# A change to a kernel

A Trainium2 kernel in Tile for eight cores. Each change is traced through the code before it is run; then its result is given, and at the end why.

## The inputs

From the reference program:

~~~python
kernel_name = 'mk_adaln_d1_jaxref_r8_3c0ce7'
~~~

The reference program's inputs, by name, type and shape, before any split over the cores:

~~~text
L0_attn_hidden_states: bfloat16 [1, 2048, 256]
L0_attn_in_proj_w: bfloat16 [1024, 256]
L0_attn_conv_w: bfloat16 [512, 1, 4]
L0_attn_conv_b: bfloat16 [512]
L0_attn_x_proj_w: bfloat16 [160, 512]
L0_attn_dt_proj_w: bfloat16 [512, 128]
L0_attn_dt_proj_b: bfloat16 [512]
L0_attn_A_log: bfloat16 [512, 16]
L0_attn_D: bfloat16 [512]
L0_attn_out_proj_w: bfloat16 [256, 512]
L0_ffn_gate_w: bfloat16 [64, 256]
L0_ffn_gu_w: bfloat16 [64, 128, 256]
L0_ffn_dp_w: bfloat16 [64, 256, 64]
L0_ffn_sh_gate_w: bfloat16 [64, 256]
L0_ffn_sh_up_w: bfloat16 [64, 256]
L0_ffn_sh_down_w: bfloat16 [256, 64]
L0_ffn_sh_gate1_w: bfloat16 [1, 256]
L0_c: bfloat16 [1, 256]
L0_wmod: bfloat16 [256, 1536]
~~~

## The kernel

This version passes the check below.

~~~python
import concourse.bass as bass
from concourse import mybir
from contextlib import ExitStack
F = mybir.ActivationFunctionType
A = mybir.AluOpType
AX = mybir.AxisListType
f32 = mybir.dt.float32
bf = mybir.dt.bfloat16
hf = mybir.dt.float16
NCH = 4
CH = 512
YS = 1024.0
LA = 8
PLAN = {18.5: [0], 19: [0], 19.5: [0], 20: [0], 20.5: [0], 21: [0], 22: [0], 22.5: [0], 23: [0], 23.5: [0], 24: [0], 24.5: [0],
        25: [0], 25.5: [0], 26: [0], 26.5: [0], 27: [0], 27.5: [0], 28: [0], 29: [0], 30: [0], 30.5: [1], 31: [0], 31.5: [1], 32: [0, 1], 32.5: [1]}
TAIL = [0, 0, 0, 0, 0, 0] + [1] * 12 + [2, 1] * 6
def input_shard_spec():
    X = ("core_a", "core_b", "hbm")
    return {
        "L0_ffn_gu_w": (X, None, None),
        "L0_ffn_dp_w": (X, None, None),
        "L0_attn_A_log": (X, None),
        "L0_attn_D": (X,),
    }
def kernel(tc, ins, outs):
    nc = tc.nc
    out = outs[0]
    v, s, g_, pe = nc.vector, nc.scalar, nc.gpsimd, nc.tensor
    x_in = ins["L0_attn_hidden_states"]
    pid = nc.partition_id()
    with ExitStack() as st:
        cst = st.enter_context(tc.sbuf_pool(name="cst", bufs=1))
        dram = st.enter_context(tc.tile_pool(name="dram", bufs=1, space=bass.MemoryType.DRAM))
        sp = st.enter_context(tc.sbuf_pool(name="sc", bufs=3))
        ap_ = st.enter_context(tc.sbuf_pool(name="ap", bufs=LA + 1))
        bp = st.enter_context(tc.sbuf_pool(name="bp", bufs=4))
        hp = st.enter_context(tc.sbuf_pool(name="hp", bufs=10))
        dtep = st.enter_context(tc.sbuf_pool(name="dtep", bufs=2))
        fw = st.enter_context(tc.sbuf_pool(name="fw", bufs=1))
        frx = ExitStack()
        fr = frx.enter_context(tc.sbuf_pool(name="fr", bufs=1))
        def T(shape, dt, name):
            return cst.tile(shape, dt, name=name)
        def FT(shape, dt, name):
            return fr.tile(shape, dt, name=name)
        wgu = [T([128, 8, 2, 512], bf, "wgu%d" % p) for p in range(2)]
        wdn = T([128, 8, 4, 256], bf, "wdn")
        dt_r = T([64, 8, 256], hf, "dt_r")
        us_r = T([64, 8, 256], hf, "us_r")
        sg_r = T([64, 8, 256], hf, "sg_r")
        Bb = T([128, 8, 256], hf, "Bb")
        Cb = T([128, 8, 256], hf, "Cb")
        y_r = [T([64, 8, 64], hf, "y_r%d" % c) for c in range(NCH)]
        NB = [128, 64, 64]
        o_r = [dram.tile([NB[b], 8, 256], bf, name="o_r%d" % b) for b in range(3)]
        sh_outs = [w[:] for w in wgu] + [wdn[:], dt_r[:], us_r[:], sg_r[:], Bb[:], Cb[:]] + [y[:] for y in y_r] + [o[:] for o in o_r]
        st.enter_context(tc.manual_schedule())
        xt = FT([128, 2, 256], bf, "xt")
        nc.sync.dma_start(out=xt[:], in_=x_in[0, bass.ds(pid * 256, 256), :].rearrange("(i p) h -> p i h", p=128))
        xh = FT([4, 256], bf, "xh")
        nc.sync.dma_start(out=xh[:], in_=x_in[0, bass.ds((pid * 256 + 2044) % 2048, 4), :])
        c_t = FT([128, 2], bf, "c_t")
        nc.scalar.dma_start(out=c_t[:], in_=ins["L0_c"][:, :].rearrange("o (k p) -> p (o k)", p=128))
        wmod = FT([128, 2, 1536], bf, "wmod")
        wmv = ins["L0_wmod"][:, :].rearrange("(k p) m -> p k m", p=128)
        nc.scalar.dma_start(out=wmod[:, :, 0:512], in_=wmv[:, :, 0:512])
        ipw = FT([128, 2, 4, 256], bf, "ipw")
        nc.sync.dma_start(out=ipw[:], in_=ins["L0_attn_in_proj_w"][:, :].rearrange("(t p m) h -> p t m h", t=2, m=4))
        xw = ins["L0_attn_x_proj_w"]
        xpw = FT([128, 512], bf, "xpw")
        nc.sync.dma_start(out=xpw[:], in_=xw[0:128, :])
        xpb = FT([32, 512], bf, "xpb")
        nc.sync.dma_start(out=xpb[:], in_=xw[128:160, :])
        dpw = FT([128, 4, 128], bf, "dpw")
        nc.sync.dma_start(out=dpw[:], in_=ins["L0_attn_dt_proj_w"][:, :].rearrange("(p m) r -> p m r", m=4))
        nc.sync.dma_start(out=wmod[:, :, 512:1536], in_=wmv[:, :, 512:1536])
        gun = fw.tile([128, 4, 2, 256], bf, name="gun")
        guv = ins["L0_ffn_gu_w"][:, :, :].rearrange("(p e) (t i) h -> t e i p h", e=2, t=2)
        for t in range(2):
            for e in range(2):
                nc.sync.dma_start(out=gun[64 * e:64 * e + 64, :, t, :], in_=guv[t, e])
        dpn = fw.tile([128, 2, 8, 64], bf, name="dpn")
        for m in range(2):
            nc.sync.dma_start(out=dpn[:, m], in_=ins["L0_ffn_dp_w"][:, 128 * m:128 * m + 128, :].rearrange("e p i -> p e i"))
        opw = fw.tile([128, 2, 512], bf, name="opw")
        nc.sync.dma_start(out=opw[:], in_=ins["L0_attn_out_proj_w"][:, :].rearrange("(m p) c -> p m c", p=128))
        xb = T([128, 3, 256], bf, "xb")
        xv = x_in[0, :, :].rearrange("(c r j) f -> r j c f", c=4, r=8)
        for h in range(2):
            nc.sync.dma_start(out=xb[64 * h:64 * h + 64, 0:1, :], in_=xv[bass.ds(pid, 1), :, h:h + 1, :].squeeze(0))
            nc.sync.dma_start(out=xb[64 * h:64 * h + 64, 1:3, :], in_=xv[bass.ds(pid, 1), :, 2:4, :].squeeze(0))
        idf = T([128, 128], f32, "idf")
        g_.memset(idf[:], 0.0)
        mhalf = T([128, 4], f32, "mhalf")
        g_.memset(mhalf[:], -0.5)
        g_.affine_select(out=idf[:], in_=idf[:], compare_op=A.not_equal, fill=1.0, base=0, pattern=[[-1, 128]], channel_multiplier=1)
        cw = FT([128, 4, 4], bf, "cw")
        g_.dma_start(out=cw[:], in_=ins["L0_attn_conv_w"][:, 0, :].rearrange("(p m) k -> p m k", m=4))
        wz = FT([128, 512], bf, "wz")
        v.memset(wz[:], 0.0)
        dum = FT([128, 1], f32, "dum")
        s.activation(dum[:], mhalf[:, 0:1], F.Silu)
        idb = T([128, 128], bf, "idb")
        v.tensor_copy(idb[:], idf[:])
        idh = T([128, 128], hf, "idh")
        v.tensor_copy(idh[:], idf[:])
        cbr = FT([128, 2, 4], bf, "cbr")
        g_.dma_start(out=cbr[:, 0, :], in_=ins["L0_attn_conv_b"][:].rearrange("(p m) -> p m", m=4))
        g_.dma_start(out=cbr[:, 1, :], in_=ins["L0_attn_dt_proj_b"][:].rearrange("(p m) -> p m", m=4))
        selbc = FT([32, 256], bf, "selbc")
        g_.tensor_copy(selbc[:].rearrange("k (q d n) -> k q d n", q=2, d=8),
                       idb[0:32, 0:32].rearrange("k (q n) -> k q n", q=2).unsqueeze(2).broadcast_to([32, 2, 8, 16]))
        msk = T([128, 8], f32, "msk")
        g_.memset(msk[:, 0:1], 0.0)
        g_.memset(msk[:, 1:8], 1.0)
        mv = FT([128, 3, 2], f32, "mv")
        g_.memset(mv[:], 1.0)
        on1 = T([64, 1], hf, "on1")
        g_.memset(on1[:], 1.0)
        cbf = FT([128, 2, 4], f32, "cbf")
        g_.tensor_copy(cbf[:], cbr[:])
        zr = T([128, 120], bf, "zr")
        g_.memset(zr[:], 0.0)
        al = FT([64, 16], bf, "al")
        g_.dma_start(out=al[:], in_=ins["L0_attn_A_log"][:, :])
        cc = st.enter_context(tc.collective(replica_groups=[list(range(8))], shared_outs=sh_outs, sems=16))
        sems = list(cc.sems)
        def xch(dst, src, **kw):
            sm = sems.pop(0)
            inc = cc.remote_dma_broadcast_einops(dst, src, remote_sem=sm, **kw)
            cc.wait_inc(sm, inc, acquire=[dst])
        PAT = "R (S a) b c -> S (a b) R c"
        AG = "R p f -> S p R f"
        fps = ExitStack()
        pp = fps.enter_context(tc.psum_pool(name="ps0", bufs=1))
        ppt = fps.enter_context(tc.psum_pool(name="pst", bufs=2))
        ppf = fps.enter_context(tc.psum_pool(name="psf", bufs=4))
        def trans(srcs, idn=idb):
            p = ppt.tile([128, 1024], bf, name="ptr")
            o = 0
            for a, M, K in srcs:
                pe.transpose(p[0:M, o:o + K], a, idn[0:K, 0:K])
                o += K
            return p
        def fp():
            return ppf.tile([128, 512], f32, name="pf")
        pw0 = fp()
        def warm(n):
            for i in range(n):
                pe.matmul(pw0[:], wz[:, 0:128], wz[:], start=True, stop=True)
        warm(16)
        st6 = FT([128, 3, 6], f32, "st6")
        for i in range(2):
            v.bn_stats(st6[:, i, :], xt[:, i, :])
        v.bn_stats(st6[0:4, 2, :], xh[:])
        for i in range(2):
            v.bn_aggr(mv[:, i, :], st6[:, i, :])
        v.bn_aggr(mv[0:4, 2, :], st6[0:4, 2, :])
        scf = FT([128, 2], f32, "scf")
        s.activation(scf[:], c_t[:], F.Silu)
        sc3 = FT([128, 2, 3], bf, "sc3")
        r1 = FT([128, 2], f32, "r1")
        r2 = FT([128, 2], f32, "r2")
        ve = FT([128, 3], f32, "ve")
        v.tensor_copy(sc3[:, :, 0], scf[:])
        v.tensor_scalar(ve[:], mv[:, :, 1], 1e-5, None, A.add)
        rs = FT([128, 3], f32, "rs")
        g_.tensor_tensor(rs[:], ve[:], mhalf[:, 0:3], A.pow)
        v.tensor_tensor(r1[:], scf[:], sc3[:, :, 0], A.subtract)
        v.tensor_copy(sc3[:, :, 1], r1[:])
        v.tensor_tensor(r2[:], r1[:], sc3[:, :, 1], A.subtract)
        v.tensor_copy(sc3[:, :, 2], r2[:])
        cdg = FT([128, 4, 4, 128], bf, "cdg")
        g_.affine_select(out=cdg[:].rearrange("p m k c -> p (m k) c"), in_=cw[:].rearrange("p m k -> p (m k)").unsqueeze(2).broadcast_to([128, 16, 128]),
                         compare_op=A.is_equal, fill=0.0, base=0, pattern=[[0, 16], [-1, 128]], channel_multiplier=1)
        sel = T([64, 1024], hf, "sel")
        g_.affine_select(out=sel[:].rearrange("k (m n) -> k m n", n=16), in_=on1[:].unsqueeze(2).broadcast_to([64, 64, 16]),
                         compare_op=A.is_equal, fill=0.0, base=0, pattern=[[-1, 64], [0, 16]], channel_multiplier=1)
        dD = FT([64, 1], bf, "dD")
        g_.dma_start(out=dD[:], in_=ins["L0_attn_D"][:].unsqueeze(1))
        gwn = fw.tile([65, 256], bf, name="gwn")
        g_.dma_start(out=gwn[0:64, :], in_=ins["L0_ffn_gate_w"][:, :])
        g_.dma_start(out=gwn[64:65, :], in_=ins["L0_ffn_sh_gate1_w"][:, :])
        shn = fw.tile([128, 256], bf, name="shn")
        g_.dma_start(out=shn[0:64, :], in_=ins["L0_ffn_sh_gate_w"][:, :])
        g_.dma_start(out=shn[64:128, :], in_=ins["L0_ffn_sh_up_w"][:, :])
        sdn = fw.tile([128, 2, 64], bf, name="sdn")
        g_.dma_start(out=sdn[:], in_=ins["L0_ffn_sh_down_w"][:, :].rearrange("(m p) i -> p m i", p=128))
        mod = T([128, 6, 2], f32, "mod")
        modf = mod[:].rearrange("p a b -> p (a b)")
        def mods(lo, hi):
            pm = pp.tile([128, 8, 3], f32, name="pm")
            for m in range(lo, hi):
                for k in range(2):
                    pe.matmul(pm[:, m - lo, :], wmod[:, k, 128 * m:128 * m + 128], sc3[:, k, :], start=(k == 0), stop=(k == 1))
            v.tensor_reduce(modf[:, lo:hi], pm[:, 0:hi - lo, :], axis=AX.X, op=A.add)
        ipT = FT([128, 2, 2, 512], bf, "ipT")
        pi = [trans([(ipw[:, t, m, 128 * k:128 * k + 128], 128, 128) for k in range(2) for m in range(4)]) for t in range(2)]
        s.copy(ipT[:, 0].rearrange("p k m -> p (k m)"), pi[0][:])
        xn = FT([128, 2, 256], hf, "xn")
        xnh = FT([4, 256], hf, "xnh")
        for i in range(2):
            v.tensor_scalar(xn[:, i, :], xt[:, i, :], mv[:, i, 0:1], rs[:, i:i + 1], A.subtract, A.mult)
        mods(0, 4)
        ca1 = FT([128, 2], f32, "ca1")
        v.tensor_scalar(ca1[:], mod[:, 1, :], 1.0, None, A.add)
        v.tensor_scalar(xnh[:], xh[:], mv[0:4, 2, 0:1], rs[0:4, 2:3], A.subtract, A.mult)
        pT = pp.tile([128, 2, 264], hf, name="pT")
        hT = FT([128, 2, 260], hf, "hT")
        for k in range(2):
            for i in range(2):
                pe.transpose(pT[:, k, 4 + 128 * i:132 + 128 * i], xn[:, i, 128 * k:128 * k + 128], idh[:])
        for k in range(2):
            pe.transpose(pT[:, k, 260:264], xnh[:, 128 * k:128 * k + 128], idh[0:4, 0:4])
        for k in range(2):
            v.tensor_scalar(hT[:, k, 4:260], pT[:, k, 4:260], ca1[:, k:k + 1], mod[:, 0, k:k + 1], A.mult, A.add)
        hh = FT([128, 2, 4], f32, "hh")
        for k in range(2):
            v.tensor_scalar(hh[:, k, :], pT[:, k, 260:264], ca1[:, k:k + 1], mod[:, 0, k:k + 1], A.mult, A.add)
        v.tensor_scalar(hT[:, :, 0:4], hh[:], msk[:, bass.ds(pid, 1)], None, A.mult)
        s.copy(ipT[:, 1].rearrange("p k m -> p (k m)"), pi[1][:])
        xpv = xpw[:].rearrange("r (p m) -> r m p", m=4)
        xbv = xpb[:].rearrange("r (p m) -> r m p", m=4)
        xpT = FT([128, 4, 128], bf, "xpT")
        xbT = FT([128, 4, 256], bf, "xbT")
        dtT = FT([128, 512], bf, "dtT")
        px_ = trans([(xpv[:, m, :], 128, 128) for m in range(4)] + [(dpw[:, m, :], 128, 128) for m in range(4)])
        warm(2)
        uu = FT([128, 4, 260], hf, "uu")
        for m in range(4):
            p = fp()
            for k in range(2):
                pe.matmul(p[:, 0:256], ipT[:, 0, k, 128 * m:128 * m + 128], hT[:, k, 4:260], start=(k == 0), stop=(k == 1))
            for k in range(2):
                pe.matmul(p[:, 256:260], ipT[:, 0, k, 128 * m:128 * m + 128], hT[:, k, 0:4], start=(k == 0), stop=(k == 1))
            if m % 2:
                s.copy(uu[:, m, 4:260], p[:, 0:256])
                s.copy(uu[:, m, 0:4], p[:, 256:260])
            else:
                v.tensor_copy(uu[:, m, 4:260], p[:, 0:256])
                v.tensor_copy(uu[:, m, 0:4], p[:, 256:260])
        v.tensor_copy(xpT[:].rearrange("p a b -> p (a b)"), px_[:, 0:512])
        v.tensor_copy(dtT[:], px_[:, 512:1024])
        pbs = []
        for h in range(2):
            pb = fp()
            for m in (2 * h, 2 * h + 1):
                pe.matmul(pb[:, 256 * (m % 2):256 * (m % 2) + 256], xbv[:, m, :], selbc[:], start=True, stop=True)
            v.tensor_copy(xbT[:, 2 * h:2 * h + 2, :].rearrange("p a b -> p (a b)"), pb[:])
        us = FT([128, 4, 256], hf, "us")
        sg = FT([128, 4, 256], hf, "sg")
        dt = FT([128, 4, 256], hf, "dt")
        for h in range(2):
            p = fp()
            for mm in range(2):
                m = 2 * h + mm
                for k in range(2):
                    pe.matmul(p[:, 256 * mm:256 * mm + 256], ipT[:, 1, k, 128 * m:128 * m + 128], hT[:, k, 4:260], start=(k == 0), stop=(k == 1))
            s.activation(sg[:, 2 * h:2 * h + 2, :].rearrange("p m t -> p (m t)"), p[:], F.Silu)
        for m in range(4):
            p = fp()
            for k in range(4):
                pe.matmul(p[:, 0:256], cdg[:, m, k, :], uu[:, m, k + 1:k + 257], start=(k == 0), stop=(k == 3))
            s.activation(us[:, m, :], p[:, 0:256], F.Silu, bias=cbf[:, 0, m:m + 1])
        xch(us_r[:], us[:], rearrange=PAT)
        px = fp()
        for k in range(4):
            pe.matmul(px[:, 0:256], xpT[:, k, :], us[:, k, :], start=(k == 0), stop=(k == 3))
        dtr = FT([128, 256], hf, "dtr")
        v.tensor_copy(dtr[:], px[:, 0:256])
        pbc = fp()
        Bl = FT([128, 256], hf, "Bl")
        Cl = FT([128, 256], hf, "Cl")
        for q in range(2):
            for k in range(4):
                pe.matmul(pbc[:, 256 * q:256 * q + 256], xbT[:, k, 128 * q:128 * q + 128], us[:, k, :], start=(k == 0), stop=(k == 3))
        for m in range(4):
            p = fp()
            pe.matmul(p[:, 0:256], dtT[:, 128 * m:128 * m + 128], dtr[:], start=True, stop=True)
            s.activation(dt[:, m, :], p[:, 0:256], F.Softplus, bias=cbf[:, 1, m:m + 1])
        v.tensor_scalar(Bl[:], pbc[:, 0:256], 1.0 / 32.0, None, A.mult)
        xch(Bb[:], Bl[:], repeat=AG)
        xch(dt_r[:], dt[:], rearrange=PAT)
        v.tensor_scalar(Cl[:], pbc[:, 256:512], 1.0 / 32.0, None, A.mult)
        xch(Cb[:], Cl[:], repeat=AG)
        xch(sg_r[:], sg[:], rearrange=PAT)
        r0 = FT([128, 8], f32, "r0")
        v.tensor_reduce(r0[:], idf[:].rearrange("p (d n) -> p d n", n=16), axis=AX.X, op=A.add)
        v.tensor_copy(zr[:, 56:64], r0[:])
        mn = FT([128, 16], f32, "mn")
        v.tensor_reduce(mn[:], idf[:].rearrange("p (d n) -> p n d", n=16), axis=AX.X, op=A.add)
        stk = T([128, 64], f32, "stk")
        v.tensor_tensor(stk[:], idf[:, 0:64], idf[:, 64:128], A.add)
        alh = FT([64, 16], hf, "alh")
        v.tensor_copy(alh[:], al[:])
        pA = pp.tile([128, 8, 16], f32, name="pm")
        for g in range(8):
            pe.matmul(pA[:, g, :], sel[:, 128 * g:128 * g + 128], alh[:], start=True, stop=True)
        am = FT([128, 8, 16], f32, "am")
        v.tensor_tensor(am[:], pA[:], mn[:].unsqueeze(1).broadcast_to([128, 8, 16]), A.mult)
        alc = FT([128, 8], f32, "alc")
        v.tensor_reduce(alc[:], am[:], axis=AX.X, op=A.add)
        ae = FT([128, 8], f32, "ae")
        s.activation(ae[:], alc[:], F.Exp)
        Acol = T([128, 8], f32, "Acol")
        v.tensor_scalar(Acol[:], ae[:], -1.0, None, A.mult)
        dDf = FT([64, 1], f32, "dDf")
        v.tensor_copy(dDf[:], dD[:])
        dgD = T([64, 64], bf, "dgD")
        v.tensor_scalar(dgD[:], idb[0:64, 0:64], dDf[:], 1.0 / YS, A.mult, A.mult)
        ogu = [T([128, 2, 512], bf, "ogu%d" % h) for h in range(2)]
        for h in range(2):
            p = trans([(gun[:, 2 * h + p_, t, 128 * k:128 * k + 128], 128, 128) for p_ in range(2) for t in range(2) for k in range(2)])
            (s.copy if h else v.tensor_copy)(ogu[h][:].rearrange("p a b -> p (a b)"), p[:])
        mods(4, 12)
        cb1 = T([128, 2], f32, "cb1")
        v.tensor_scalar(cb1[:], mod[:, 4, :], 1.0, None, A.add)
        gab = []
        for i, q in enumerate((2, 5)):
            t1 = FT([128, 2], f32, "gt1%d" % i)
            t2 = FT([128, 2], f32, "gt2%d" % i)
            gg = T([128, 2], f32, "gg%d" % i)
            v.scalar_tensor_tensor(t1[:], mod[:, q, :], -1.0, mod[:, q, :], A.mult, A.max)
            v.tensor_scalar(t2[:], mod[:, q, :], 0.0, 2.0, A.is_ge, A.mult)
            v.tensor_scalar(t1[:], t1[:], 0.25, None, A.max)
            v.scalar_tensor_tensor(gg[:], t2[:], -1.0, t1[:], A.add, A.mult)
            gab.append(gg)
        ga, gb = gab
        fps.close()
        Bf = Bb[:].rearrange("p r t -> p (r t)")
        Cf = Cb[:].rearrange("p r t -> p (r t)")
        dtf = dt_r[:].rearrange("p r t -> p (r t)")
        usf = us_r[:].rearrange("p r t -> p (r t)")
        sgf = sg_r[:].rearrange("p r t -> p (r t)")
        frx.close()
        sx = ExitStack()
        mo = st.enter_context(tc.sbuf_pool(name="mo", bufs=1))
        mo2 = st.enter_context(tc.sbuf_pool(name="mo2", bufs=2))
        ppm = st.enter_context(tc.psum_pool(name="psm", bufs=1))
        ppg = st.enter_context(tc.psum_pool(name="psg", bufs=3))
        ppd = st.enter_context(tc.psum_pool(name="psd", bufs=2))
        ppy = st.enter_context(tc.psum_pool(name="psy", bufs=1))
        dtu_r = cst.tile([64, 2048], hf, name="dtu_r")
        dte, aq, bq, hq, py = {}, {}, {}, {}, {}
        def mul_dtu(t0, t1):
            v.tensor_tensor(dtu_r[:, t0:t1], dtf[:, t0:t1], usf[:, t0:t1], A.mult)
        def load_dte(c):
            t0 = c * CH
            t = dtep.tile([128, 8, CH], hf, name="dte")
            for g in range(8):
                nc.sync.dma_start(out=t[:, g, :], in_=dtu_r[8 * g:8 * g + 8, t0:t0 + CH].unsqueeze(1).broadcast_to([8, 16, CH]))
            dte[c] = t
        def exp_u(i):
            c, g = divmod(i, 8)
            pd = ppd.tile([128, CH], f32, name="pd")
            pe.matmul(pd[:], sel[:, 128 * g:128 * g + 128], dtf[:, c * CH:(c + 1) * CH], start=True, stop=True)
            aq[i] = ap_.tile([128, CH], f32, name="a")
            s.activation(aq[i][:], pd[:], F.Exp, scale=Acol[:, g:g + 1])
        def b_u(i):
            c, g = divmod(i, 8)
            bq[i] = bp.tile([128, CH], hf, name="b")
            g_.tensor_tensor(bq[i][:], dte[c][:, g, :], Bf[:, c * CH:(c + 1) * CH], A.mult)
        def sc_u(i):
            c, g = divmod(i, 8)
            t0, t1 = c * CH, (c + 1) * CH
            hq[i] = hp.tile([128, CH], hf, name="h")
            v.tensor_tensor_scan(hq[i][:], aq.pop(i)[:], bq.pop(i)[:], 0.0 if c == 0 else hq[i - 8][:, CH - 1:CH], A.mult, A.add)
        def c_u(i):
            c, g = divmod(i, 8)
            t0, t1 = c * CH, (c + 1) * CH
            if g == 0:
                py[c] = ppy.tile([64, CH], f32, name="py")
                pe.matmul(py[c][:], dgD[:], usf[:, t0:t1], start=True, stop=False)
            hc = sp.tile([128, CH], hf, name="hc")
            v.tensor_tensor(hc[:], hq[i][:], Cf[:, t0:t1], A.mult)
            pe.matmul(py[c][:], zr[:, 56 - 8 * g:120 - 8 * g], hc[:], start=False, stop=(g == 7))
        def y_u(c):
            yg = mo2.tile([64, CH], hf, name="yg")
            v.tensor_tensor(yg[:], py[c][:], sgf[:, c * CH:(c + 1) * CH], A.mult)
            xch(y_r[c][:], yg[:], rearrange="R p (S j) -> S p R j")
        def trans2(srcs):
            p = ppg.tile([128, 1024], bf, name="pg")
            o = 0
            for a, M, K in srcs:
                pe.transpose(p[0:M, o:o + K], a, idb[0:K, 0:K])
                o += K
            return p
        odn = T([128, 4, 256], bf, "odn")
        woT = T([64, 8, 256], bf, "woT")
        gwT = T([128, 2, 65], f32, "gwT")
        shT = T([128, 2, 128], bf, "shT")
        sdT = T([64, 256], bf, "sdT")
        def prep():
            dpg = fw.tile([128, 2, 512], bf, name="dpg")
            for m in range(2):
                v.tensor_scalar(dpg[:, m, :], dpn[:, m].rearrange("p e i -> p (e i)"), gb[:, m:m + 1], None, A.mult)
            yield
            p = trans2([(dpg[:, m, 128 * p_:128 * p_ + 128], 128, 128) for p_ in range(4) for m in range(2)])
            s.copy(odn[:].rearrange("p a b -> p (a b)"), p[:])
            yield
            og = fw.tile([128, 2, 512], bf, name="og")
            for m in range(2):
                v.tensor_scalar(og[:, m, :], opw[:, m, :], ga[:, m:m + 1], None, A.mult)
            yield
            for h in range(2):
                yield
                p = trans2([(og[:, m, 64 * R:64 * R + 64], 64, 128) for R in range(4 * h, 4 * h + 4) for m in range(2)])
                s.copy(woT[:, 4 * h:4 * h + 4, :].rearrange("p r h -> p (r h)"), p[0:64, :])
            yield
            p = ppg.tile([128, 1024], bf, name="pg")
            for k in range(2):
                pe.transpose(p[:, 66 * k:66 * k + 65], gwn[:, 128 * k:128 * k + 128], idb[0:65, 0:65])
                pe.transpose(p[:, 256 + 128 * k:384 + 128 * k], shn[:, 128 * k:128 * k + 128], idb[:])
            for k in range(2):
                s.copy(gwT[:, k, :], p[:, 66 * k:66 * k + 65])
            s.copy(shT[:].rearrange("p k m -> p (k m)"), p[:, 256:512])
            yield
            sdg = fw.tile([128, 2, 64], bf, name="sdg")
            for m in range(2):
                v.tensor_scalar(sdg[:, m, :], sdn[:, m, :], gb[:, m:m + 1], None, A.mult)
            p = trans2([(sdg[:, m, :], 64, 128) for m in range(2)])
            s.copy(sdT[:], p[0:64, 0:256])
            yield
        def back(b, silu):
            big = b == 0
            po = ppm.tile([128, 256], f32, name="po")
            for R in range(8):
                for h in range(2):
                    pe.matmul(po[64 * h:64 * h + 64, :], y_r[h if big else b + 1][:, R, :], woT[:, R, :], start=(R == 0), stop=(R == 7))
            x1 = mo2.tile([128, 256], f32, name="x1")
            v.scalar_tensor_tensor(x1[:], po[:], YS, xb[:, b, :], A.mult, A.add)
            yield
            s6 = mo.tile([128, 6], f32, name="s6")
            v.bn_stats(s6[:], x1[:])
            yield
            m2 = mo.tile([128, 2], f32, name="m2")
            v.bn_aggr(m2[:], s6[:])
            yield
            ve = mo.tile([128, 1], f32, name="ve2")
            v.tensor_scalar(ve[:], m2[:, 1:2], 1e-5, None, A.add)
            r = mo.tile([128, 1], f32, name="r2_")
            g_.tensor_tensor(r[:], ve[:], mhalf[:, 0:1], A.pow)
            yield
            xn2 = mo.tile([128, 256], f32, name="xn2")
            v.tensor_scalar(xn2[:], x1[:], m2[:, 0:1], r[:], A.subtract, A.mult)
            pt = ppm.tile([128, 2, 128], f32, name="po")
            for k in range(2):
                pe.transpose(pt[:, k, :], xn2[:, 128 * k:128 * k + 128], idf[:])
            h2f = mo.tile([128, 2, 128], f32, name="h2f")
            h2 = mo2.tile([128, 2, 128], hf, name="h2")
            for k in range(2):
                s.activation(h2f[:, k, :], pt[:, k, :], F.Identity, bias=mod[:, 3, k:k + 1], scale=cb1[:, k:k + 1])
            g_.tensor_copy(h2[:], h2f[:])
            yield
            pl = ppm.tile([128, 65], f32, name="po")
            for k in range(2):
                pe.matmul(pl[:], h2f[:, k, :], gwT[:, k, :], start=(k == 0), stop=(k == 1))
            m8 = mo.tile([128, 8], f32, name="m8")
            v.max(m8[:], pl[:, 0:64])
            yield
            nm = mo.tile([128, 1], f32, name="nm")
            v.tensor_scalar(nm[:], m8[:, 0:1], -1.0, None, A.mult)
            rp = mo.tile([128, 64], f32, name="rp")
            v.match_replace(rp[:], m8[:], pl[:, 0:64], -3.0e38)
            yield
            mk = mo.tile([128, 64], f32, name="mk")
            v.tensor_tensor(mk[:], rp[:], pl[:, 0:64], A.not_equal)
            th = mo.tile([128, 1], f32, name="th")
            s.activation(th[:], pl[:, 64:65], F.Tanh, scale=0.5)
            ex = mo.tile([128, 64], f32, name="ex")
            s.activation(ex[:], pl[:, 0:64], F.Exp, bias=nm[:])
            yield
            em = mo.tile([128, 64], f32, name="em")
            sm = mo.tile([128, 1], f32, name="sm")
            v.scalar_tensor_tensor(em[:], ex[:], 1.0, mk[:], A.mult, A.mult, accum_out=sm[:])
            yield
            ri = mo.tile([128, 1], f32, name="ri")
            v.reciprocal(ri[:], sm[:])
            wsc = 1.0 if silu else 0.5
            sgt = mo2.tile([128, 1], f32, name="sgt")
            v.tensor_scalar(sgt[:], th[:], 1.0, 0.5 * wsc, A.add, A.mult)
            yield
            W2 = mo2.tile([128, 4, 8, 2], hf, name="W2")
            if big:
                v.tensor_scalar(W2[:], em[:].rearrange("t (r p e) -> t p r e", p=4, e=2), ri[:], wsc, A.mult, A.mult)
            else:
                for h in range(2):
                    hs = slice(64 * h, 64 * h + 64)
                    v.tensor_scalar(W2[hs, :, 0:4, :], em[hs, 32 * h:32 * h + 32].rearrange("t (r p e) -> t p r e", p=4, e=2), ri[hs, :], wsc, A.mult, A.mult)
            yield
            nq = 8 if big else 4
            def gu(q, t):
                pg = ppg.tile([128, 512], f32, name="pg")
                p_, r0_ = (q // 2, 4 * (q % 2)) if big else (q, 0)
                for k in range(2):
                    o = 256 * t + 128 * k
                    if big:
                        pe.matmul(pg[:], h2[:, k, :], wgu[p_ // 2][:, r0_:r0_ + 4, p_ % 2, o:o + 128], start=(k == 0), stop=(k == 1))
                    else:
                        for h in range(2):
                            pe.matmul(pg[64 * h:64 * h + 64, :], h2[:, k, 64 * h:64 * h + 64], wgu[p_ // 2][:, 4 * h:4 * h + 4, p_ % 2, o:o + 128], start=(k == 0), stop=(k == 1))
                return pg
            psh = ppm.tile([128, 128], f32, name="po")
            for k in range(2):
                pe.matmul(psh[:], h2[:, k, :], shT[:, k, :], start=(k == 0), stop=(k == 1))
            S = mo.tile([128, 8, 512], hf, name="S")
            ssh = mo.tile([128, 64], hf, name="ssh")
            if silu:
                s.activation(ssh[:], psh[:, 0:64], F.Silu)
            else:
                s.activation(ssh[:], psh[:, 0:64], F.Tanh, scale=0.5)
            ush = mo.tile([128, 64], hf, name="ush")
            s.copy(ush[:], psh[:, 64:128])
            if not silu:
                gsh = mo.tile([128, 64], hf, name="gsh")
                v.scalar_tensor_tensor(gsh[:], ssh[:], 1.0, psh[:, 0:64], A.add, A.mult)
                ssh = gsh
            tsh = mo.tile([128, 64], bf, name="tsh")
            if silu:
                for q in range(nq):
                    pg = gu(q, 0)
                    s.activation(S[:, q, :], pg[:], F.Silu)
                    if q % 2:
                        yield "silu"
            v.scalar_tensor_tensor(tsh[:], ush[:], sgt[:], ssh[:], A.mult, A.mult)
            pst = ppm.tile([64, 128], bf, name="po")
            pe.transpose(pst[:], tsh[:], idb[:])
            tshT = mo.tile([64, 128], bf, name="tshT")
            s.copy(tshT[:], pst[:])
            pout = ppm.tile([128, 256], f32, name="pout")
            pe.matmul(pout[0:128 if big else 64, :], tshT[:, 0:128 if big else 64], sdT[:], start=True, stop=False)
            yield
            pend = []
            def down(q, tT):
                p_, r0_ = (q // 2, 4 * (q % 2)) if big else (q, 0)
                for r_ in range(4):
                    if big:
                        pe.matmul(pout[:], tT[:, r_, :], wdn[:, r0_ + r_, p_, :], start=False, stop=(q == nq - 1 and r_ == 3))
                    else:
                        for h in range(2):
                            pe.matmul(pout[64 * h:64 * h + 64, :], tT[:, r_, 64 * h:64 * h + 64], wdn[:, 4 * h + r_, p_, :],
                                      start=(h == 1 and q == 0 and r_ == 0), stop=(q == nq - 1 and r_ == 3))
            def mid(q, sw, u16):
                t2 = mo2.tile([128, 512], bf, name="t2")
                v.tensor_tensor(t2[:], sw[:], u16[:], A.mult)
                pt2 = ppg.tile([128, 4, 128], bf, name="pg")
                for r_ in range(4):
                    pe.transpose(pt2[:, r_, :], t2[:, 128 * r_:128 * r_ + 128], idb[:])
                tT = mo2.tile([128, 4, 128], bf, name="tT")
                (v.tensor_copy if not silu or q % 2 else s.copy)(tT[:], pt2[:])
                return tT
            m_, d_ = None, None
            for q in range(nq + 2):
                if q < nq:
                    if silu:
                        sq = S[:, q, :]
                    else:
                        pg = gu(q, 0)
                        tq = mo2.tile([128, 512], hf, name="tq")
                        s.activation(tq[:], pg[:], F.Tanh, scale=0.5)
                        s_ = mo2.tile([128, 512], hf, name="s_")
                        v.scalar_tensor_tensor(s_[:], tq[:], 1.0, pg[:], A.add, A.mult)
                        sq = s_[:]
                    pu = gu(q, 1)
                    u16 = mo2.tile([128, 512], hf, name="u16")
                    s.copy(u16[:], pu[:])
                    Wq = (W2[:, q // 2, 4 * (q % 2):4 * (q % 2) + 4, :] if big else W2[:, q, 0:4, :]).rearrange("p r e -> p (r e)")
                    sw = mo2.tile([128, 512], hf, name="sw")
                    g_.tensor_tensor(sw[:].rearrange("p (e i) -> p e i", i=64), sq.rearrange("p (e i) -> p e i", i=64),
                                     Wq.unsqueeze(2).broadcast_to([128, 8, 64]), A.mult)
                nd = None
                if m_ is not None:
                    nd = (m_[0], mid(*m_))
                if d_ is not None:
                    down(*d_)
                d_ = nd
                m_ = (q, sw, u16) if q < nq else None
                yield
            ob = mo2.tile([128, 256], bf, name="ob")
            if big:
                v.tensor_tensor(ob[:], pout[:], x1[:], A.add)
                src = ob[:]
            else:
                of = mo.tile([128, 256], f32, name="of")
                v.scalar_tensor_tensor(of[:], x1[:], 0.5, pout[:], A.mult, A.add)
                pf = ppm.tile([64, 256], f32, name="po")
                pe.matmul(pf[:], stk[:], of[:], start=True, stop=True)
                v.tensor_copy(ob[0:64, :], pf[:])
                src = ob[0:64, :]
            xch(o_r[b][:], src, repeat=AG)
            if big:
                for h in range(2):
                    nc.sync.dma_start(out=out[0, 512 * h:512 * h + 512, :].rearrange("(r j) f -> j r f", r=8), in_=o_r[b][64 * h:64 * h + 64])
            else:
                nc.sync.dma_start(out=out[0, 512 + 512 * b:1024 + 512 * b, :].rearrange("(r j) f -> j r f", r=8), in_=o_r[b][:])
        mul_dtu(0, CH)
        load_dte(0)
        mul_dtu(CH, 4 * CH)
        load_dte(1)
        ne = nb = 0
        gens = {}
        hold = False
        pg_ = prep()
        def step(b):
            if b not in gens:
                gens[b] = back(b, b == 0)
            return next(gens[b], None) == "silu"
        for i in range(33):
            while ne < min(32, i + LA) and not hold:
                exp_u(ne)
                ne += 1
            while nb < min(32, i + 2):
                b_u(nb)
                nb += 1
            if i < 32:
                sc_u(i)
            for b in PLAN.get(i, ()):
                hold = step(b)
            if i:
                c_u(i - 1)
                if i % 8 == 0:
                    y_u(i // 8 - 1)
            if i == 1:
                xch(wgu[0][:].rearrange("p r a b -> p r (a b)"), ogu[0][:].rearrange("p a b -> p (a b)"), repeat=AG)
            elif i == 3:
                xch(wgu[1][:].rearrange("p r a b -> p r (a b)"), ogu[1][:].rearrange("p a b -> p (a b)"), repeat=AG)
            elif i == 9:
                xch(wdn[:].rearrange("p r a b -> p r (a b)"), odn[:].rearrange("p a b -> p (a b)"), repeat=AG)
            if 1 <= i < 9:
                next(pg_, None)
            if i in (8, 16):
                load_dte(i // 8 + 1)
            for b in PLAN.get(i + 0.5, ()):
                hold = step(b)
        for b in TAIL:
            step(b)
        for b in range(3):
            for _ in gens[b]:
                pass
~~~

## The check

Each version is built for the chip and then run in the instruction-level simulator with its race detector on. The run must end, and the outputs must be finite and agree with the reference within bounds. A version can fail by a data race, a semaphore race, a deadlock, NaN or inf, wrong values, a read of memory that it has not written, or a refusal by the build. The simulator fills memory that was never written with NaN and refuses most reads of bytes that still belong to an earlier tile. Tile gives a tile its slot at its first write; tiles of one tag take their slots in the order in which the code first writes them, while other ready work may be reordered; a deadlock over slots is found when the kernel is built. The race detector takes semaphore waits and drains, with what follows from them, as order. Queue order serves between TensorE's matmuls and transposes, except in the row-tile case below; on another engine it does not order a compute instruction's write after an earlier compute instruction's read, whatever the distance. It also counts as data races, when nothing orders them, two engines on one PSUM bank and 32-partition quadrant, reads included; two matmuls from different row tiles of one tiling mode into one bank and quadrant; and two Pool instructions in which different Q7 cores both read or both write the same 16 partitions, the cores being counted from each operand's start partition. A wait on an engine's compute instruction covers its earlier compute instructions. Most reads of SBUF or PSUM bytes last written under another tensor's name are refused, padding included.

## Change 1, to the kernel above

~~~diff
--- before.py
+++ after.py
@@ -11,9 +11,8 @@
 CH = 512
 YS = 1024.0
 LA = 8
-PLAN = {18.5: [0], 19: [0], 19.5: [0], 20: [0], 20.5: [0], 21: [0], 22: [0], 22.5: [0], 23: [0], 23.5: [0], 24: [0], 24.5: [0],
-        25: [0], 25.5: [0], 26: [0], 26.5: [0], 27: [0], 27.5: [0], 28: [0], 29: [0], 30: [0], 30.5: [1], 31: [0], 31.5: [1], 32: [0, 1], 32.5: [1]}
-TAIL = [0, 0, 0, 0, 0, 0] + [1] * 12 + [2, 1] * 6
+PLAN = {19: [0], 19.5: [0], 20: [0], 20.5: [0], 21: [0], 21.5: [0], 22: [0], 22.5: [0], 23: [0], 23.5: [0], 24: [0], 24.5: [0], 25: [0], 25.5: [0], 26: [0], 26.5: [0], 27: [0], 27.5: [0], 28: [0], 28.5: [0], 29: [0], 29.5: [0], 30: [0], 30.5: [0], 31: [0], 31.5: [0], 32: [0], 32.5: [0]}
+TAIL = [0, 0, 1, 0, 1, 0, 1, 0, 1, 0, 1] + [1] * 7 + [2, 1] * 7
 def input_shard_spec():
     X = ("core_a", "core_b", "hbm")
     return {
@@ -117,12 +116,6 @@
         g_.memset(mv[:], 1.0)
         on1 = T([64, 1], hf, "on1")
         g_.memset(on1[:], 1.0)
-        cbf = FT([128, 2, 4], f32, "cbf")
-        g_.tensor_copy(cbf[:], cbr[:])
-        zr = T([128, 120], bf, "zr")
-        g_.memset(zr[:], 0.0)
-        al = FT([64, 16], bf, "al")
-        g_.dma_start(out=al[:], in_=ins["L0_attn_A_log"][:, :])
         cc = st.enter_context(tc.collective(replica_groups=[list(range(8))], shared_outs=sh_outs, sems=16))
         sems = list(cc.sems)
         def xch(dst, src, **kw):
@@ -176,6 +169,12 @@
         sel = T([64, 1024], hf, "sel")
         g_.affine_select(out=sel[:].rearrange("k (m n) -> k m n", n=16), in_=on1[:].unsqueeze(2).broadcast_to([64, 64, 16]),
                          compare_op=A.is_equal, fill=0.0, base=0, pattern=[[-1, 64], [0, 16]], channel_multiplier=1)
+        cbf = FT([128, 2, 4], f32, "cbf")
+        g_.tensor_copy(cbf[:], cbr[:])
+        zr = T([128, 120], bf, "zr")
+        g_.memset(zr[:], 0.0)
+        al = FT([64, 16], bf, "al")
+        g_.dma_start(out=al[:], in_=ins["L0_attn_A_log"][:, :])
         dD = FT([64, 1], bf, "dD")
         g_.dma_start(out=dD[:], in_=ins["L0_attn_D"][:].unsqueeze(1))
         gwn = fw.tile([65, 256], bf, name="gwn")
@@ -195,8 +194,8 @@
                     pe.matmul(pm[:, m - lo, :], wmod[:, k, 128 * m:128 * m + 128], sc3[:, k, :], start=(k == 0), stop=(k == 1))
             v.tensor_reduce(modf[:, lo:hi], pm[:, 0:hi - lo, :], axis=AX.X, op=A.add)
         ipT = FT([128, 2, 2, 512], bf, "ipT")
-        pi = [trans([(ipw[:, t, m, 128 * k:128 * k + 128], 128, 128) for k in range(2) for m in range(4)]) for t in range(2)]
-        s.copy(ipT[:, 0].rearrange("p k m -> p (k m)"), pi[0][:])
+        pi = lambda ts: [trans([(ipw[:, t, m, 128 * k:128 * k + 128], 128, 128) for k in range(2) for m in range(4)]) for t in ts]
+        s.copy(ipT[:, 0].rearrange("p k m -> p (k m)"), pi([0])[0][:])
         xn = FT([128, 2, 256], hf, "xn")
         xnh = FT([4, 256], hf, "xnh")
         for i in range(2):
@@ -218,14 +217,17 @@
         for k in range(2):
             v.tensor_scalar(hh[:, k, :], pT[:, k, 260:264], ca1[:, k:k + 1], mod[:, 0, k:k + 1], A.mult, A.add)
         v.tensor_scalar(hT[:, :, 0:4], hh[:], msk[:, bass.ds(pid, 1)], None, A.mult)
-        s.copy(ipT[:, 1].rearrange("p k m -> p (k m)"), pi[1][:])
         xpv = xpw[:].rearrange("r (p m) -> r m p", m=4)
         xbv = xpb[:].rearrange("r (p m) -> r m p", m=4)
         xpT = FT([128, 4, 128], bf, "xpT")
         xbT = FT([128, 4, 256], bf, "xbT")
         dtT = FT([128, 512], bf, "dtT")
+        for h in range(2):
+            pb = fp()
+            for m in (2 * h, 2 * h + 1):
+                pe.matmul(pb[:, 256 * (m % 2):256 * (m % 2) + 256], xbv[:, m, :], selbc[:], start=True, stop=True)
+            s.copy(xbT[:, 2 * h:2 * h + 2, :].rearrange("p a b -> p (a b)"), pb[:])
         px_ = trans([(xpv[:, m, :], 128, 128) for m in range(4)] + [(dpw[:, m, :], 128, 128) for m in range(4)])
-        warm(2)
         uu = FT([128, 4, 260], hf, "uu")
         for m in range(4):
             p = fp()
@@ -241,22 +243,9 @@
                 v.tensor_copy(uu[:, m, 0:4], p[:, 256:260])
         v.tensor_copy(xpT[:].rearrange("p a b -> p (a b)"), px_[:, 0:512])
         v.tensor_copy(dtT[:], px_[:, 512:1024])
-        pbs = []
-        for h in range(2):
-            pb = fp()
-            for m in (2 * h, 2 * h + 1):
-                pe.matmul(pb[:, 256 * (m % 2):256 * (m % 2) + 256], xbv[:, m, :], selbc[:], start=True, stop=True)
-            v.tensor_copy(xbT[:, 2 * h:2 * h + 2, :].rearrange("p a b -> p (a b)"), pb[:])
         us = FT([128, 4, 256], hf, "us")
         sg = FT([128, 4, 256], hf, "sg")
         dt = FT([128, 4, 256], hf, "dt")
-        for h in range(2):
-            p = fp()
-            for mm in range(2):
-                m = 2 * h + mm
-                for k in range(2):
-                    pe.matmul(p[:, 256 * mm:256 * mm + 256], ipT[:, 1, k, 128 * m:128 * m + 128], hT[:, k, 4:260], start=(k == 0), stop=(k == 1))
-            s.activation(sg[:, 2 * h:2 * h + 2, :].rearrange("p m t -> p (m t)"), p[:], F.Silu)
         for m in range(4):
             p = fp()
             for k in range(4):
@@ -283,7 +272,6 @@
         xch(dt_r[:], dt[:], rearrange=PAT)
         v.tensor_scalar(Cl[:], pbc[:, 256:512], 1.0 / 32.0, None, A.mult)
         xch(Cb[:], Cl[:], repeat=AG)
-        xch(sg_r[:], sg[:], rearrange=PAT)
         r0 = FT([128, 8], f32, "r0")
         v.tensor_reduce(r0[:], idf[:].rearrange("p (d n) -> p d n", n=16), axis=AX.X, op=A.add)
         v.tensor_copy(zr[:, 56:64], r0[:])
@@ -304,6 +292,17 @@
         s.activation(ae[:], alc[:], F.Exp)
         Acol = T([128, 8], f32, "Acol")
         v.tensor_scalar(Acol[:], ae[:], -1.0, None, A.mult)
+        s.copy(ipT[:, 1].rearrange("p k m -> p (k m)"), pi([1])[0][:])
+        for h in range(2):
+            p = fp()
+            for mm in range(2):
+                m = 2 * h + mm
+                for k in range(2):
+                    pe.matmul(p[:, 256 * mm:256 * mm + 256], ipT[:, 1, k, 128 * m:128 * m + 128], hT[:, k, 4:260], start=(k == 0), stop=(k == 1))
+            th = FT([128, 512], hf, "sgt%d" % h)
+            s.activation(th[:], p[:], F.Tanh, scale=0.5)
+            v.scalar_tensor_tensor(sg[:, 2 * h:2 * h + 2, :].rearrange("p m t -> p (m t)"), th[:], 1.0, p[:], A.add, A.mult)
+        xch(sg_r[:], sg[:], rearrange=PAT)
         dDf = FT([64, 1], f32, "dDf")
         v.tensor_copy(dDf[:], dD[:])
         dgD = T([64, 64], bf, "dgD")
@@ -347,7 +346,7 @@
         def load_dte(c):
             t0 = c * CH
             t = dtep.tile([128, 8, CH], hf, name="dte")
-            for g in range(8):
+            for g in range(2 if c == 0 else 0, 8):
                 nc.sync.dma_start(out=t[:, g, :], in_=dtu_r[8 * g:8 * g + 8, t0:t0 + CH].unsqueeze(1).broadcast_to([8, 16, CH]))
             dte[c] = t
         def exp_u(i):
@@ -359,6 +358,11 @@
         def b_u(i):
             c, g = divmod(i, 8)
             bq[i] = bp.tile([128, CH], hf, name="b")
+            if i < 2:
+                pu = ppg.tile([128, CH], f32, name="pg")
+                pe.matmul(pu[:], sel[:, 128 * g:128 * g + 128], dtu_r[:, 0:CH], start=True, stop=True)
+                v.tensor_tensor(bq[i][:], pu[:], Bf[:, 0:CH], A.mult)
+                return
             g_.tensor_tensor(bq[i][:], dte[c][:, g, :], Bf[:, c * CH:(c + 1) * CH], A.mult)
         def sc_u(i):
             c, g = divmod(i, 8)
@@ -428,7 +432,7 @@
                 for h in range(2):
                     pe.matmul(po[64 * h:64 * h + 64, :], y_r[h if big else b + 1][:, R, :], woT[:, R, :], start=(R == 0), stop=(R == 7))
             x1 = mo2.tile([128, 256], f32, name="x1")
-            v.scalar_tensor_tensor(x1[:], po[:], YS, xb[:, b, :], A.mult, A.add)
+            v.scalar_tensor_tensor(x1[:], po[:], YS * 0.5, xb[:, b, :], A.mult, A.add)
             yield
             s6 = mo.tile([128, 6], f32, name="s6")
             v.bn_stats(s6[:], x1[:])
@@ -583,7 +587,7 @@
             else:
                 of = mo.tile([128, 256], f32, name="of")
                 v.scalar_tensor_tensor(of[:], x1[:], 0.5, pout[:], A.mult, A.add)
-                pf = ppm.tile([64, 256], f32, name="po")
+                pf = ppg.tile([64, 256], f32, name="pg")
                 pe.matmul(pf[:], stk[:], of[:], start=True, stop=True)
                 v.tensor_copy(ob[0:64, :], pf[:])
                 src = ob[0:64, :]
@@ -605,11 +609,15 @@
             if b not in gens:
                 gens[b] = back(b, b == 0)
             return next(gens[b], None) == "silu"
+        b_u(0)
+        exp_u(0)
+        exp_u(1)
+        ne, nb = 2, 1
         for i in range(33):
             while ne < min(32, i + LA) and not hold:
                 exp_u(ne)
                 ne += 1
-            while nb < min(32, i + 2):
+            while nb < min(32, i + 2 + (i > 0)):
                 b_u(nb)
                 nb += 1
             if i < 32:
@@ -620,11 +628,11 @@
                 c_u(i - 1)
                 if i % 8 == 0:
                     y_u(i // 8 - 1)
-            if i == 1:
+            if i == 4:
                 xch(wgu[0][:].rearrange("p r a b -> p r (a b)"), ogu[0][:].rearrange("p a b -> p (a b)"), repeat=AG)
-            elif i == 3:
+            elif i == 6:
                 xch(wgu[1][:].rearrange("p r a b -> p r (a b)"), ogu[1][:].rearrange("p a b -> p (a b)"), repeat=AG)
-            elif i == 9:
+            elif i == 12:
                 xch(wdn[:].rearrange("p r a b -> p r (a b)"), odn[:].rearrange("p a b -> p (a b)"), repeat=AG)
             if 1 <= i < 9:
                 next(pg_, None)
~~~

### Trace

1. The hunks in order.
 - PLAN/TAIL: step order of `back(0..2)`, so lifetimes in tags `po`, `pout`, `pg` and in `mo`/`mo2`.
 - `cbf`, `zr`, `al` set-up moves later on Pool.
 - `pi` becomes a lambda; `ipT[:, 1]` is filled later; tag `ptr`.
 - The `xbT` block moves before `px_`, with `s.copy`; `warm(2)` goes; tag `pf`.
 - The `sg` block and `xch(sg_r…)` move after `Acol`; Silu becomes Tanh plus `scalar_tensor_tensor`; new `sgt0`, `sgt1` in `fr`.
 - `load_dte(0)` skips g = 0, 1; `b_u(0)` and `b_u(1)` use a matmul into tag `pg`.
 - `YS * 0.5` in `x1`; `pf` moves from `ppm`/`po` to `ppg`/`pg`.
 - The start of the scan loop and the `b_u` lookahead; `wgu`/`wdn` exchanges at i = 4, 6, 12.

2. PLAN. `back(0)` yields 11 times up to `W2`, four times with "silu", once after the first `pout` matmul, and ten times in `range(nq + 2)`: 26 yields, ending on call 27. PLAN holds 28 entries, from 19 to 32.5 by halves. Call 27 falls at i = 32, so `back(0)` ends there and the remaining 0s return None harmlessly. Its first call reads `y_r[0]` and `y_r[1]`; `y_u(1)` is emitted at i = 16, before 19. The silu calls fall at 24.5 to 26. At i = 24 `ne` reaches min(32, 32), so `hold` starves no `sc_u`.

3. TAIL. `back(1)` has 11 + 1 + 6 = 18 yields and ends on call 19. TAIL gives five 1s, then seven, which is twelve, before the first 2; then `[2, 1] * 7`. So call k of `back(2)` precedes call 12 + k of `back(1)`. `y_u(2)` is at i = 24 and `y_u(3)` at i = 32, both before their readers.
 Can the single `po` slot deadlock? `back(1)` reads `psh` and `pst` for the last time within call 12, so the slot is free for `back(2)`. Calls 13 to 18 use `pg` and `pout` only. At call 19, `back(2)` has made seven calls; its `pl` still occupies `po`, because call 8 reads it for `mk`, `th`, `ex`. A `pf` in `po` would have met that live tile, but `pf = ppg.tile([64, 256], f32, name="pg")` avoids it. All `pg` tiles of `back(1)` are consumed by then. Closed.

4. Other shared slots in that overlap. `x1` (two slots): the third takes the one from `back(0)`, whose last read is in `ob`, already emitted. `h2` likewise: `back(1)` reads its own until call 16, while `back(2)` writes the other slot in call 5. `m8`, `rp`, `xn2`, `h2f` of `back(1)` are dead by call 12. `W2`, `pout` and `sgt` of `back(2)` come at call 10 or later, after `back(1)` is over. No slot cycle appears.

5. Pool set-up. Is `cbf`, `zr` or `al` read before its new place? `cbf` is first read by the `us` activation, `zr[:, 56:64]` is written after the exchanges, and `al` is read by `alh`; all follow. The new neighbours are `affine_select` into `sel`, the copy, and the memset. All operands start at partition 0, so a given Q7 core serves the same 16 partitions in each. Closed by the start partitions.

6. Tag `ptr` (two slots): `pi([0])`, `px_`, `pi([1])`, then two `ogu` tiles. Each is read by a copy emitted before the next reuse of its slot. `hT` and `ipw` stay in `fr` until `frx.close()`, so the late `ipT[:, 1]` and `sg` matmuls read live data.

7. Tag `pf` (four slots): `pw0`, two `pb`, four for `uu`, four for `us`, `px`, `pbc`, four for `dt`, then two for `sg`. `pw0` has no use after `warm(16)`, so dropping `warm(2)` only frees it sooner. `pbc` lives across the `dt` tiles; its readers `Bl` and `Cl` are on VectorE, and no VectorE instruction ahead of them waits on a `dt` tile. Is `xbT` ready before `pbc`? Its ACT copies are emitted earlier. The two matmuls per `pb` bank each have `start=True` on disjoint columns and nothing accumulates afterwards, so the clearing of written bits that the Trainium skill's PSUM page describes does no harm. The same holds in `sg`: the mm = 0 group has ended when mm = 1 starts.

8. `sg`. `th` = tanh(p/2), then `(th + 1) * p` = 2·silu(p). The operands are SBUF fp16 and one PSUM fp32 tensor; the PSUM page allows one PSUM tensor input on VectorE. ACT and DVE both read the bank of `p`, but DVE needs `th`, which orders them. Does the factor 2 reach the output? `yg` = `py`·`sg` is doubled, and `py` is y/1024 (two factors of 1/32, and `1.0 / YS` in `dgD`). `YS * 0.5` gives 1024·y/1024 again. `x1` is the only reader of `y_r`, for all three blocks. Closed.

9. Space: `sgt0` and `sgt1` add 2048 bytes to `fr`. Rough sums: `cst` 95.2 kB, the scan pools 52.2 kB, `fw` 13.8 kB, `fr` about 44.2 kB; about 205,400 bytes of about 208 KiB usable. It fits by roughly 7 KiB, and `mo` plus `mo2` are smaller than the `fr` they replace. The PSUM banks are 2 + 3 + 2 + 1 = 8, with no new tag.

10. Exchange order. There are 5 early, 2 + 1 weight, 4 `y` and 3 output exchanges: 15 of 16 semaphores, each popped once and in the same order on every core. `sg_r` is first read in `y_u(0)` at i = 8, after its exchange. `odn` is written on the second `prep` step (i = 2), before i = 12; `wgu` is first read at 24.5. The source `sg` is written by DVE before its send, and is a tracked access of an `fr` tile. How the collective places its waits is not printed.

11. `b_u(0)` and `b_u(1)`. `sel[:, 128 * g:128 * g + 128]` has a 1 where k = 8g + d for column 16d + n, so `pu` row 16d + n is `dtu_r[8g + d]`, just what `load_dte` would broadcast. Operands: fp16 [64,128] and [64,512], output one fp32 bank. DVE reads `pu` and fp16 `Bf`: legal. `mul_dtu(0, CH)` writes columns 0:512 before it. `dte[0][:, 0:2, :]` stays unwritten; is it read? `b_u` returns for i < 2, so only g = 2..7 are read. Closed.

12. The loop. Before it: `b_u(0)`, exps 0 and 1. At i = 0: exps 2 to 7 (eight of nine `a` slots), `b_u(1)`, `sc_u(0)`. At i = 1: `b_u(2)`, `b_u(3)`, `sc_u(1)`. At i = 14: `b_u(16)` needs `dte[2]`, loaded at i = 8. At i = 22: `b_u(24)` needs `dte[3]`, loaded at i = 16. Live `b` tiles before `sc_u(i)` are i, i+1, i+2: three of four. Slot reuse in `dtep`: `dte[2]` follows `b_u(7)`, emitted at i = 5; `dte[3]` follows `b_u(15)`, emitted at i = 13.
 PE issues `pu`, the `pd` tiles, `pu`; ACT drains `pd` without needing the scan, so no cycle. `prep` needs `pg` slots released by the two DVE products, emitted earlier.

13. Weighing. No fault was found. The riskiest new access is `pf` against the overlap of `back(1)` and `back(2)`, closed by its `ppg`/`pg` allocation; next is the unloaded part of `dte[0]`, closed by the `return` in `b_u`. The residual risk is the unprinted collective. The forecast is a pass.

Verdict before the run: it passes the check (chance of passing: 84 in 100).

### Result

The version passed the check.

## Why change 1 passed

A near version deadlocked:

~~~text
concourse.bass_interp.DeadlockException: Deadlock detected!
Tile po_1595 (needed by I-1596, InstMatmult from kernel.py::591) is waiting for a slot of tag 'po' (without tag= or offset=, a tile's tag is its name) of pool 'psm' (bufs=1); all of that tag's slots are held by po_1575.
If the tiles on a line above must be live at the same time, raise bufs= for their tag or give some of them another tag.
Core 0, ins I-1597, InstTensorCopy from kernel.py::592 deadlocked waiting for instruction I-1596, InstMatmult from kernel.py::591 to complete in instruction I-1597
[cut]
~~~

From that version to this one:

~~~diff
--- before.py
+++ after.py
@@ -588,5 +588,5 @@
                 of = mo.tile([128, 256], f32, name="of")
                 v.scalar_tensor_tensor(of[:], x1[:], 0.5, pout[:], A.mult, A.add)
-                pf = ppm.tile([64, 256], f32, name="po")
+                pf = ppg.tile([64, 256], f32, name="pg")
                 pe.matmul(pf[:], stk[:], of[:], start=True, stop=True)
                 v.tensor_copy(ob[0:64, :], pf[:])
~~~

The riskiest place is where `back(1)` finishes inside `back(2)`. The new TAIL puts 12 calls of `back(1)` before the first 2, then `[2, 1] * 7`. `back(1)` has 18 yields and ends on call 19, just after call 7 of `back(2)`. By then `back(2)` has put `pl` into tag `po` of `psm` (`bufs=1`). Its remaining readers `mk`, `th` and `ex` belong to call 8, which comes only in the final loop.

The near version allocated `pf` from that same tag. Its message says so: `po_1595`, needed by matmul I-1596, waits while `po_1575` holds the slot. `po_1575` is `pl`: tiles of one tag are first written in code order, and `pl` of `back(2)` is the last `po` tile written before `pf`. I-1597, the copy of `pf`, waits for I-1596. The `mk` instruction that must release `pl` is emitted later on VectorE, which under the kernel's `tc.manual_schedule()` issues in code order, so it sits behind I-1597 and the cycle closes.

`pf = ppg.tile([64, 256], f32, name="pg")` breaks it: `pg` has three slots, and the `pg` tiles of `back(1)` have all been read by then.

In the kernel before the change, `pf` stood in `po` safely. Sixteen 1s preceded the first 2, so `back(1)` ended after call 3 of `back(2)`, when its first `po` tile had been read and `pt` was not yet written.

The slot rule comes from the message and the code; the order on VectorE from the kernel's `tc.manual_schedule()`.

The trace in hindsight. The forecast was right. Step 3 decided it: it counted twelve 1s before the first 2 and seven calls of `back(2)` at call 19, named `pl` as the tile still in `po`, and closed the matter by the `ppg` line. The near run confirms that hazard.

Step 8 has one false phrase: "`x1` is the only reader of `y_r`". The matmuls into `po` read `y_r`, and `x1` reads `po`. The scale argument stands, since 2 × `YS * 0.5` gives `YS`, and `x1` is the only use of that `po` tile.

Step 10 left the collective's unprinted wait placement open; the pass settles it for the simulator, as it does the rough space sum of step 9. The kernel was not run on a chip.

To carry over. When a change interleaves two generators that share a one-slot PSUM tag, count the calls of each at every write to that tag, and check that the holder's last reader is not queued behind an instruction that waits for the new tile.
